# A change to a kernel

A Trainium2 kernel in raw Bass. Each change is traced through the code before it is run; then its result is given, and at the end why.

## The inputs

From the reference program:

~~~python
kernel_name = 'mk_cond_seq_d4_seqx_r8_e497c7'
~~~

The reference program's inputs, by name, type and shape:

~~~text
x: float32 [4, 256, 128]
cond_1024: float32 [4, 128]
mask_BxSxSx11_ik0: int32 [4, 256, 256, 11]
L0_cond_W_mod: float32 [128, 768]
L0_cond_b_mod: float32 [768]
L0_cond_W_qkv: float32 [128, 3072]
L0_cond_W_out: float32 [1024, 128]
L0_cond_b_out: float32 [128]
L0_cond_W1: float32 [128, 512]
L0_cond_b1: float32 [512]
L0_cond_W2: float32 [512, 128]
L0_cond_b2: float32 [128]
L1_cond_W_self: float32 [128, 256]
L1_cond_b_self: float32 [128]
L1_cond_w_bias: float32 [11]
L1_cond_b_bias: float32 []
L1_cond_Wq: float32 [2, 128, 128]
L1_cond_bq: float32 [2, 128]
L1_cond_Wk: float32 [2, 128, 128]
L1_cond_bk: float32 [2, 128]
L1_cond_Wout: float32 [2, 16, 8, 128]
L1_cond_bout: float32 [2, 128]
L2_cond_ln_g: float32 [128]
L2_cond_ln_b: float32 [128]
L2_cond_Wg: float32 [128, 128]
L2_cond_bg: float32 [128]
L2_cond_Wb: float32 [128, 128]
L2_cond_bb: float32 [128]
L2_cond_Wqkv: float32 [384, 128]
L2_cond_bqkv: float32 [384]
L2_cond_Wp: float32 [128, 128]
L2_cond_bp: float32 [128]
L2_cond_W1: float32 [512, 128]
L2_cond_b1: float32 [512]
L2_cond_W2: float32 [128, 512]
L2_cond_b2: float32 [128]
L3_cond_Wqkv: float32 [128, 384]
L3_cond_Wproj: float32 [128, 128]
L3_cond_bproj: float32 [128]
L3_cond_W1: float32 [128, 512]
L3_cond_b1: float32 [512]
L3_cond_W2: float32 [512, 128]
L3_cond_b2: float32 [128]
L3_cond_g1: float32 [128]
L3_cond_be1: float32 [128]
L3_cond_g2: float32 [128]
L3_cond_be2: float32 [128]
L3_cond_Wada: float32 [128, 768]
L3_cond_bada: float32 [768]
~~~

## The kernel

This version passes the check below. Parts that the changes do not touch are left out, as marked.

~~~python
import math
from contextlib import ExitStack
import concourse.bass as bass
from concourse import mybir
ALU = mybir.AluOpType
ACT = mybir.ActivationFunctionType
AX_X = mybir.AxisListType.X
F32 = mybir.dt.float32
BF16 = mybir.dt.bfloat16
I32 = mybir.dt.int32
B, T, D = 4, 256, 128
ROOMS = 2
H_ROOMS = 3
NT = T // 128
H = 16
DH0 = 64
DH = D // H
FF = 512
FC = FF // 128
NG, NL = 20, 11
NEG = -9000000000000000.0
MASKED = -1.0e30
EPS = 1e-5
W0_COLS = dict(mod=6 * D, v=H * DH0, out=8 * D, w1=FF, w2=FF)
W1_COLS = dict(self_v=D, self_q=D, q=2 * D, k=2 * D, out=2 * D)
W2_COLS = dict(gamma=D, beta=D, q=D, k=D, v=D)
W3_COLS = dict(q=D, k=D, v=D, w1=FF, w2=FF, ada=6 * D)
VEC_COLS = dict(mods=14, b_out0=1, b2_0=1, b1_0=4, b_self=1, bq1=2, bk1=2, bout1=2,
                ln_g=1, ln_b=1, bq2=1, bk2=1, bp=1, bproj=1, b2_3=1, b1_3=4, g1=1, be1=1, g2=1, be2=1, cond=4)
def columns(widths):
    at, out = 0, {}
    for name, n in widths.items():
        out[name] = (at, at + n)
        at += n
    return out, at
W0_AT, W0_N = columns(W0_COLS)
W1_AT, W1_N = columns(W1_COLS)
W2_AT, W2_N = columns(W2_COLS)
W3_AT, W3_N = columns(W3_COLS)
VEC_AT, VEC_N = columns(VEC_COLS)
(SC0A, SH0A, G0A, GB0A, SC0B, SH0B, G0B, GB0B, SC2, SH2, G2, GB2,
 SC3A, SH3A, G3A, GB3A, SC3B, SH3B, G3B, GB3B) = range(20)
MODS = 20
POOLF = ACTF = DVEF = True
GH = 4
GROUPS = H // GH
ST_LAG = GH + 2
PV_LAG = ST_LAG + 2
O_LAG = PV_LAG + 1
STEPS = H + O_LAG + 1
PT_RING = 3
EXP_LN_SET = "natural_log_exp_and_others"
GELU_SET = "gelu_and_others"
PARTS = 3
SLOTS = PARTS * PARTS
HEADS_PER_O = {0: 2, 2: 4, 3: 4}
EXP_SCALE = {0: float(DH0) ** -0.5, 2: 1.0, 3: float(DH) ** -0.5}
L1_UNITS = 2 * NT
L1_LAG = 5
ATTENTIONS = [(layer, b) for layer in (0, 2, 3) for b in range(B)]
HEAVY = [phase for layer, b in ATTENTIONS for phase in ([("gv", b)] if layer == 0 else []) + [("attention", layer, b)]]
def before(layer, b):
    return [("norm", "0a", b)] if layer == 0 else [("norm", f"{layer}a", b), ("qkv", layer, b)]
def after(layer, b):
    return {0: [("norm", "0b", b), ("mlp", 0, b), ("layer1", b)], 2: [("norm", "2b", b)],
            3: [("norm", "3b", b), ("mlp", 3, b)]}[layer]
LIGHT = before(0, 0) + before(0, 1) + [("edges", b) for b in range(B)]
for _n, _a in enumerate(ATTENTIONS):
    LIGHT += before(*ATTENTIONS[_n + ROOMS]) if _n + ROOMS < len(ATTENTIONS) else []
    LIGHT += [("project", *_a)] + after(*_a)
FM_TICK = 5
Y_TICK = 2
TICKS = dict(norm=FM_TICK + 2, edges=8, gv=H // 2 + 2 * NT + 1, attention=2 * STEPS, project=2, mlp=Y_TICK + 2, layer1=7 + L1_UNITS + L1_LAG + 1, qkv=5)
STACK_TICKS = 18
LIGHT_TICKS = 1
U_BASE = {a: H * n for n, a in enumerate(ATTENTIONS)}
G_BASE = {a: GROUPS * n for n, a in enumerate(ATTENTIONS)}
O_BASE = {a: sum(H // HEADS_PER_O[x[0]] for x in ATTENTIONS[:n]) for n, a in enumerate(ATTENTIONS)}
NORMS = [p for p in LIGHT if p[0] == "norm"]
NORMS_TO_H = [p for p in NORMS if p[1] != "2b"]
X_UPDATES = [p for p in LIGHT if p[0] in ("project", "mlp", "layer1") or p[:2] == ("norm", "2b")]
QKVS = [p for p in LIGHT if p[0] == "qkv"]
MLPS = [p for p in LIGHT if p[0] == "mlp"]
def x_before(phase):
    earlier = [p for p in LIGHT[:LIGHT.index(phase)] if p in X_UPDATES and p[-1] == phase[-1]]
    return X_UPDATES.index(earlier[-1]) + 1 if earlier else 0
def x_after(*phase):
    return X_UPDATES.index(phase) + 1
def h_after(name, b):
    return NORMS_TO_H.index(("norm", name, b)) + 1
def mT_step_of(group):
    return GH * (group + 1) + 1
SCORE_TICKS = 2 * H - 1
def schedule():
    order, ticks, ended = [], {}, {}
    step = 0
    def tick(phase):
        order[-1][phase in LIGHT].append(phase)
        ticks[phase] = ticks.get(phase, 0) + 1
        if ticks[phase] == TICKS[phase[0]]:
            ended[phase] = step
    def can_start(phase):
        name, *args = phase
        if name == "gv":
            return ("norm", "0a", *args) in ended
        if name == "attention":
            layer, b = args
            n = ATTENTIONS.index((layer, b))
            if n >= ROOMS and ("project", *ATTENTIONS[n - ROOMS]) not in ended:
                return False
            return ticks.get(("gv", b), 0) >= 2 if layer == 0 else ended.get(("qkv", layer, b), step) + STACK_TICKS <= step
        if name == "project":
            return ("attention", *args) in ended
        if name == "norm" and args[0] == "0a":
            return args[1] < H_ROOMS or ("attention", 0, args[1] - H_ROOMS) in ended
        if name == "qkv":
            return ticks.get(("attention", *ATTENTIONS[ATTENTIONS.index(tuple(args)) - ROOMS]), 0) > SCORE_TICKS
        return True
    while len(ended) < len(HEAVY) + len(LIGHT):
        order.append(([], []))
        last = None
        for phase in HEAVY:
            if phase not in ended and (phase in ticks or (can_start(phase) and (
                    last is None or last[0] == "gv" or ticks.get(last, 0) > SCORE_TICKS))):
                tick(phase)
            last = phase
        for _ in range(LIGHT_TICKS):
            phase = next((p for p in LIGHT if p not in ended), None)
            if phase and (phase in ticks or can_start(phase)):
                tick(phase)
        step += 1
    return order
def walk(phases, light_first=False):
    going = {}
    for heavy, light in SCHEDULE:
        for phase in light + heavy if light_first else heavy + light:
            if phase not in going:
                name, *args = phase
                going[phase] = phases[name](*args) if name in phases else iter(())
            next(going[phase], None)
def mT_step(i):
    return next((g for g in range(GROUPS) if mT_step_of(g) == i), None)
SCHEDULE = schedule()
def s_plan():
    plan = []
    def gv(b):
        for n in range(H // 2):
            plan.append(("G", n, b))
            yield
        for t in range(NT):
            for name in ("V by act", "V by dve"):
                plan.append((name, t, b))
                yield
    def attention(*a):
        for i in range(STEPS):
            if i < H:
                plan.append(("s", U_BASE[a] + i))
            yield
            if mT_step(i) is not None:
                plan.append(("mT", G_BASE[a] + mT_step(i)))
            yield
    walk(dict(gv=gv, attention=attention))
    return plan
S_PLAN = s_plan()
S_BANK_OF = {key: n % 2 for n, key in enumerate(S_PLAN)}
def o_at(layer, i):
    v, n = i - O_LAG, HEADS_PER_O[layer]
    return v // n if 0 <= v < H and v % n == n - 1 else None
def work_plan():
    plan = []
    def norm(name, b):
        plan.append(("tok", name, b))
        for _ in range(FM_TICK):
            yield
        plan.append(("fm", name, b))
        yield
    def project(layer, b):
        plan.append(("proj", layer, b))
        yield
    def mlp(layer, b):
        plan.extend(("ff", layer, c, b) for c in range(2))
        for _ in range(Y_TICK):
            yield
        plan.append(("y", layer, b))
        yield
    def layer1(b):
        plan.append(("nz", b))
        yield
        yield
        plan.append(("sf", b))
        yield
        yield
        plan.extend([("q1", b), ("k1", b)])
        yield
        plan.append(("v1", b))
        yield
        yield
        for i in range(L1_UNITS + L1_LAG):
            if 0 <= i - 5 < L1_UNITS:
                plan.append(("y1", i - 5, b))
            if i < L1_UNITS:
                plan.append(("s1", i, b))
            if 0 <= i - 4 < L1_UNITS:
                plan.append(("wT", i - 4, b))
            yield
    def qkv(layer, b):
        plan.extend([("qk", layer, b), ("v", layer, b)])
        yield
    walk(dict(norm=norm, project=project, mlp=mlp, layer1=layer1, qkv=qkv))
    return {key: n for n, key in enumerate(plan)}
WORK = work_plan()
def cond_seq_kernel(nc, x_t, adj, w0, wqk0, w1, w2, w3, wp2, wproj3, vecs, rows, out_t):
    with ExitStack() as ctx:
        def sb(name, shape, dt=F32):
            return ctx.enter_context(nc.sbuf_tensor(name, shape, dt))
        def sem(name):
            return ctx.enter_context(nc.semaphore(name))
        w0s = sb("w0s", [128, W0_N])
        w1s = sb("w1s", [128, W1_N])
        w2s = sb("w2s", [128, W2_N])
        w3s = sb("w3s", [128, W3_N])
        wpad = {2: sb("wp2s", [128, 4, D]), 3: sb("wproj3s", [128, 4, D])}
        vec = sb("vec", [128, VEC_N])
        bv2 = sb("bv2", [128, D])
        wbias = sb("wbias", [128, NL + 1])
        a0 = sb("a0", [128, H, D])
        ident = sb("ident", [128, 128])
        identb = sb("identb", [128, 128], BF16)
        ones = sb("ones", [128, 64])
        eps = sb("eps", [128, 1])
        lnd = sb("lnd", [128, 1])
        zero = sb("zero", [128, 1])
        sel = sb("sel", [128, GH, 128], BF16)
        mask_qk = sb("mask_qk", [128, 128], BF16)
        mask_kq = sb("mask_kq", [128, 128], BF16)
        mask1 = sb("mask1", [128, H, NG])
        mask2 = sb("mask2", [128, 4, D])
        silu = sb("silu", [128, 3, B])
        raw = sb("raw", [128, 14, B])
        mods_all = sb("mods_all", [128, MODS, B])
        qw_all = sb("qw_all", [1, B, D])
        bq1s = sb("bq1s", [128, 2])
        bout1 = sb("bout1", [128, 1])
        xT = sb("xT", [128, B, T])
        xb = sb("xb", [128, B, T])
        keep1 = sb("keep1", [128, B, 2, NT * NG])
        bias1 = sb("bias1", [128, B, 2, NT * NG])
        hT0 = sb("hT0", [128, H_ROOMS, T])
        hTb = sb("hTb", [128, H_ROOMS, T], BF16)
        big = sb("big", [128, ROOMS, H * T])
        gT = big[:, :, :].rearrange("p r (h t) -> p r h t", h=H)
        stacks = big[:, :, :].bitcast(BF16).rearrange("p r (s h t) -> p r s h t", s=2, h=H)
        room = sb("room", [128, ROOMS, NT * H * DH0])
        wqk0s = room[0:DH0, :, :].rearrange("p s (h n) -> p s h n", h=H)
        v0 = room[:, :, :].rearrange("p r (t n) -> p r t n", t=NT)
        room3 = sb("room3", [128, ROOMS, H * T // 2])
        gTb = room3[:, :, :].bitcast(BF16).rearrange("p r (h t) -> p r h t", h=H)
        parts = room3[:, :, 0:3 * T].bitcast(BF16).rearrange("p r (n s t) -> p r n s t", s=2, n=PARTS)
        rest = room3[:, :, 3 * T:5 * T].rearrange("p r (s t) -> p r s t", s=2)
        oT = sb("oT", [128, ROOMS, 8, T])
        vpad = sb("vpad", [128, H_ROOMS, NT, H, 32])
        adj_s = sb("adj_s", [128, ROOMS, 2, NT, NG * NL], I32)
        hL = sb("hL", [128, T])
        stats = sb("stats", [128, NT, 6])
        mv = sb("mv", [128, NT, 2])
        lnv = sb("lnv", [128, NT])
        rstd = sb("rstd", [128, NT])
        xn = sb("xn", [128, NT, 128])
        room5 = sb("room5", [128, FC * T])
        ff = room5[:, :].rearrange("p (c t) -> p c t", c=FC)
        vbd = room5[:, :].rearrange("p (d c n) -> p d c n", d=2, c=4)
        wT = sb("wT", [128, 2, 4 * D])
# ... lines 273 to 278 left out
        cond1 = sb("cond1", [128, 2, NT * NG])
# ... lines 280 to 293 left out
        psum = ctx.enter_context(nc.psum_tensor("psum", [128, 8, 512], F32))
        S_BANK, ST_BANK, O_BANK, W_BANK = 0, 2, 4, 6
        scratch = nc.dram_tensor("scratch", [ROOMS, PARTS, 2, D, T], BF16).ap()
# ... lines 297 to 308 left out
        def col(at, name, i=0, n=1):
            return vec[:, VEC_AT[name][0] + i:VEC_AT[name][0] + i + n]
        with nc.Block() as block:
# ... lines 312 to 328 left out
            def _(pool):
                done = [0]
                def step(ins):
                    done[0] += 1
                    ins.then_inc(consts_step, 1)
                    pool.wait_ge(consts_step, done[0])
                nc.gpsimd.memset(wpad[2][:], 0.0).then_inc(pads_zero, 1)
                nc.gpsimd.memset(wpad[3][:], 0.0).then_inc(pads_zero, 1)
                step(nc.gpsimd.memset(ident[:], 0.0))
                step(nc.gpsimd.affine_select(out=ident[:], in_=ident[:], compare_op=ALU.not_equal, fill=1.0, base=0,
                                             pattern=[[-1, 128]], channel_multiplier=1))
                nc.gpsimd.tensor_copy(identb[:], ident[:]).then_inc(consts, 1)
                step(nc.gpsimd.memset(sel[:], 0.0))
                for part in range(2):
                    step(nc.gpsimd.affine_select(out=sel[:], in_=sel[:], compare_op=ALU.not_equal, fill=1.0,
                                                 base=-GH * part, pattern=[[-1, GH], [0, 128]], channel_multiplier=1))
                step(nc.gpsimd.memset(mask_qk[:], 0.0))
                step(nc.gpsimd.memset(mask_kq[:], 0.0))
                step(nc.gpsimd.affine_select(out=mask_qk[:], in_=mask_qk[:], compare_op=ALU.is_ge, fill=MASKED, base=0,
                                             pattern=[[-1, 128]], channel_multiplier=1))
                step(nc.gpsimd.affine_select(out=mask_kq[:], in_=mask_kq[:], compare_op=ALU.is_ge, fill=MASKED, base=0,
                                             pattern=[[1, 128]], channel_multiplier=-1))
                step(nc.gpsimd.memset(mask1[:], 1.0))
                step(nc.gpsimd.affine_select(out=mask1[:], in_=mask1[:], compare_op=ALU.is_ge, fill=0.0, base=0,
                                             pattern=[[-DH, H], [0, NG]], channel_multiplier=1))
                step(nc.gpsimd.affine_select(out=mask1[:], in_=mask1[:], compare_op=ALU.is_ge, fill=0.0, base=DH - 1,
                                             pattern=[[DH, H], [0, NG]], channel_multiplier=-1))
                m2v = mask2[:, :, :].rearrange("p c (h g) -> p c h g", g=DH)
                step(nc.gpsimd.memset(mask2[:], 1.0))
                step(nc.gpsimd.affine_select(out=m2v, in_=m2v, compare_op=ALU.is_ge, fill=0.0, base=0,
                                             pattern=[[128, 4], [-32, H], [0, DH]], channel_multiplier=1))
                step(nc.gpsimd.affine_select(out=m2v, in_=m2v, compare_op=ALU.is_ge, fill=0.0, base=31,
                                             pattern=[[-128, 4], [32, H], [0, DH]], channel_multiplier=-1))
                nc.gpsimd.memset(m2[:], 0.0)
# ... lines 363 to 370 left out
            def _(act):
                act.wait_ge(weights_in, 16 * 16)
                nc.scalar.activation(silu[:, 0, :], col(0, "cond", 0, B), ACT.Exp, scale=-1.0).then_inc(act_exp_c, 1)
                for n in range(4):
                    act.wait_ge(a0_full, n + 1)
                    nc.scalar.copy(a0[:, 4 * n:4 * n + 4, :], psum[:, n % 2, :]).then_inc(a0_free, 1)
            @block.vector
            def _(dve):
                done = [0]
                def step(ins):
                    done[0] += 1
                    ins.then_inc(setup_step, 1)
                    dve.wait_ge(setup_step, done[0])
                dve.wait_ge(weights_in, 16 * 16)
                dve.wait_ge(act_exp_c, 1)
                step(nc.vector.tensor_scalar(silu[:, 1, :], silu[:, 0, :], 1.0, None, ALU.add))
                step(nc.vector.reciprocal(silu[:, 2, :], silu[:, 1, :]))
                nc.vector.tensor_tensor(silu[:, 0, :], silu[:, 2, :], col(0, "cond", 0, B), ALU.mult).then_inc(silu_ready, 1)
                dve.wait_ge(mods_full, 1)
                bm = col(0, "mods", 0, 14)
                step(nc.vector.tensor_tensor(raw[:, :, :], psum[:, 2, 0:14 * B].rearrange("p (c b) -> p c b", b=B),
                                             bm.unsqueeze(2).broadcast_to([128, 14, B]), ALU.add))
                def mod(i):
                    return mods_all[:, i, :]
                def block_mods(base, sc, sh, gate, bias):
                    nc.vector.tensor_scalar(mod(base), raw[:, sc, :], 1.0, None, ALU.add)
                    nc.vector.tensor_copy(mod(base + 1), raw[:, sh, :])
                    nc.vector.tensor_copy(mod(base + 2), raw[:, gate, :])
                    step(nc.vector.tensor_scalar(mod(base + 3), raw[:, gate, :], bias, None, ALU.mult))
                block_mods(SC0A, 1, 0, 2, col(0, "b_out0"))
                block_mods(SC0B, 4, 3, 5, col(0, "b2_0"))
                block_mods(SC3A, 7, 6, 8, col(0, "bproj"))
                block_mods(SC3B, 10, 9, 11, col(0, "b2_3"))
                for sc, g, be in ((SC3A, "g1", "be1"), (SC3B, "g2", "be2")):
                    step(nc.vector.scalar_tensor_tensor(out=mod(sc + 1), in0=mod(sc), scalar=col(0, be), in1=mod(sc + 1),
                                                        op0=ALU.mult, op1=ALU.add))
                    step(nc.vector.tensor_scalar(mod(sc), mod(sc), col(0, g), None, ALU.mult))
                nc.vector.tensor_scalar(mod(SC2), raw[:, 12, :], col(0, "ln_g"), None, ALU.mult)
                nc.vector.scalar_tensor_tensor(out=mod(SH2), in0=raw[:, 12, :], scalar=col(0, "ln_b"), in1=raw[:, 13, :],
                                               op0=ALU.mult, op1=ALU.add)
                step(nc.vector.memset(mod(G2), 1.0))
                step(nc.vector.tensor_scalar(mod(GB2), mod(G2), col(0, "bp"), None, ALU.mult))
                nc.vector.tensor_scalar(bq1s[:], col(0, "bq1", 0, 2), float(DH) ** -0.5, None, ALU.mult)
                nc.vector.tensor_tensor(bout1[:], col(0, "bout1", 0), col(0, "bout1", 1), ALU.add)
# ... lines 415 to 479 left out
        adjw_ready = sem("adjw_ready")
        cond_step = sem("cond_step")
        nz_ready = sem("nz_ready")
        sf_ready = sem("sf_ready")
# ... lines 484 to 498 left out
        def slot(key):
            return WORK[key] % 2
        def bank(key):
            return psum[:, W_BANK + slot(key), :]
        def wait_full(eng, key):
            eng.wait_ge(work_full[slot(key)], WORK[key] // 2 + 1)
        read_by = {}
        in_order = list(WORK)
        def wait_free(pe, key):
            if WORK[key] >= 2:
                signal, value = read_by[in_order[WORK[key] - 2]]
                pe.wait_ge(signal, value)
        def s_bank(*key):
            return psum[:, S_BANK + S_BANK_OF[key], :]
        def wait_s_bank_free(pe, *key):
            at = S_PLAN.index(key)
            if at >= 2:
                kind, n, *b = S_PLAN[at - 2]
                reader, of_batch = {"s": (max_done, 0), "mT": (mT_ready, 0), "G": (g_ready, H // 2),
                                    "V by act": (v_by_act, NT), "V by dve": (v_by_dve, NT)}[kind]
                pe.wait_ge(reader, n + 1 + (of_batch * b[0] if b else 0))
        def mod(i, b):
            return mods_all[:, i, b:b + 1]
        with nc.Block() as block:
            @block.sync
            def _(sp):
                for b in range(B):
                    sp.dma_start(xT[:, b, :], x_t[b]).then_inc(x_loaded[b], 16)
                for b in range(B):
                    if b >= ROOMS:
                        sp.wait_ge(cond_step, 7 * (b - ROOMS) + 4)
                    for n in range(NT):
                        nodes = slice(n * 128, (n + 1) * 128)
# ... lines 532 to 558 left out
            def _(pool):
                zeros = [0]
                latest = {}
                def attention(layer, b):
                    q0 = 128 if layer == 3 else 0
                    for i in range(STEPS):
# ... lines 565 to 574 left out
                        n = i - H - ST_LAG
                        if layer == 0 and b >= B - ROOMS and n >= 0:
                            for signal, value in latest.items():
                                pool.wait_ge(signal, value)
# ... lines 579 to 585 left out
                def layer1(b):
# ... lines 587 to 589 left out
                    for i in range(L1_UNITS + 4):
                        if i < L1_UNITS:
                            pool.wait_ge(aff_masked, first + i + 1)
                            if i == 0:
                                pool.wait_ge(cond_step, 7 * (b + 1))
                            t, d = i // 2, i % 2
                            bias = bias1[:, b, d, t * NG:(t + 1) * NG].unsqueeze(1).broadcast_to([128, H, NG])
# ... lines 597 to 615 left out
                        yield
                walk(dict(attention=attention, layer1=layer1), light_first=POOLF)
            @block.scalar
            def _(act):
                def norm(name, b):
                    n = NORMS.index(("norm", name, b))
                    yield
                    yield
                    act.wait_ge(mv_ready, NT * (n + 1))
                    nc.scalar.activation(lnv[:], mv[:, :, 1], ACT.Ln, bias=eps[:, 0:1]
                                         ).then_inc(lnv_ready, 1)
                    act.wait_ge(lnv_ready, n + 1)
                    nc.scalar.activation(rstd[:], lnv[:], ACT.Exp, scale=-0.5).then_inc(rstd_ready, 1)
                def gv(b):
# ... lines 630 to 636 left out
                    for t in range(NT):
# ... lines 638 to 642 left out
                        yield
                def attention(layer, b):
                    width = NT * T if layer != 3 else T + 128
                    for i in range(STEPS):
# ... lines 647 to 672 left out
                def mlp(layer, b):
                    yield
                    nc.scalar.preload_act_table_set(GELU_SET)
                    for c in range(FC):
                        key = ("ff", layer, c // 2, b)
                        wait_full(act, key)
                        done = FC * MLPS.index(("mlp", layer, b)) + c + 1
                        nc.scalar.activation(ff[:, c, :], bank(key)[:, (c % 2) * T:(c % 2 + 1) * T], ACT.Gelu,
                                             bias=col(0, "b1_0" if layer == 0 else "b1_3", c)
                                             ).then_inc(ff_ready, 1)
                        read_by[key] = (ff_ready, done)
                    nc.scalar.preload_act_table_set(EXP_LN_SET)
# ... lines 685 to 709 left out
                            key = ("wT", w, b)
                            wait_full(act, key)
                            if w >= 2:
                                wait_full(act, ("y1", w - 2, b))
                            nc.scalar.copy(wT[:, w % 2, :], bank(key)).then_inc(wT_ready, 1)
                            read_by[key] = (wT_ready, first + w + 1)
                        yield
                def qkv(layer, b):
                    a = QKVS.index(("qkv", layer, b))
                    yield
                    act.wait_ge(s_full, U_BASE[ATTENTIONS[B + a - ROOMS]] + H)
                    if a >= ROOMS:
                        for p in range(PARTS):
                            act.wait_ge(part_in_dram[p], 16 * (a - ROOMS + 1))
                    key = ("qk", layer, b)
                    wait_full(act, key)
                    for s, name in enumerate("qk"):
                        nc.scalar.activation(parts[:, b % ROOMS, 0, s], bank(key)[:, s * T:(s + 1) * T], ACT.Identity,
                                             bias=col(0, f"b{name}2") if layer == 2 else zero[:, 0:1]
                                             ).then_inc(part1_ready, 1)
                    yield
                    yield
                    act.wait_ge(rest_ready, 2 * (a + 1))
                    nc.scalar.copy(parts[:, b % ROOMS, 1], rest[:, b % ROOMS]).then_inc(part2_ready, 1)
                nc.scalar.preload_act_table_set(EXP_LN_SET)
                walk(dict(norm=norm, gv=gv, attention=attention, mlp=mlp, layer1=layer1, qkv=qkv), light_first=ACTF)
            @block.vector
            def _(dve):
                xbs = [0]
                xb_at = [0] * B
                def residual(b, x_updates, gb):
                    if x_updates:
                        dve.wait_ge(x_ready, x_updates)
                    else:
                        dve.wait_ge(x_loaded[b], 16)
                    xbs[0] += 1
                    xb_at[b] = xbs[0]
                    nc.vector.tensor_scalar(xb[:, b], xT[:, b], mod(gb, b), None, ALU.add).then_inc(xb_ready, 1)
                def gated(key, b, gate, x_updates):
                    wait_full(dve, key)
                    dve.wait_ge(xb_ready, xb_at[b])
                    nc.vector.scalar_tensor_tensor(out=xT[:, b], in0=bank(key)[:, 0:T], scalar=mod(gate, b),
                                                   in1=xb[:, b], op0=ALU.mult, op1=ALU.add
                                                   ).then_inc(x_ready, 1)
                    read_by[key] = (x_ready, x_updates)
                def norm(name, b):
                    sc = {"0a": SC0A, "0b": SC0B, "2a": SC2, "2b": SC2, "3a": SC3A, "3b": SC3B}[name]
                    gb = {"0a": GB0A, "0b": GB0B, "2a": GB2, "2b": SH2, "3a": GB3A, "3b": GB3B}[name]
                    n = NORMS.index(("norm", name, b))
                    tok, fm = ("tok", name, b), ("fm", name, b)
                    yield
                    wait_full(dve, tok)
                    for t in range(NT):
                        nc.vector.bn_stats(stats[:, t, :], bank(tok)[:, t * 128:(t + 1) * 128]
                                           ).then_inc(stats_ready, 1)
                    for t in range(NT):
                        dve.wait_ge(stats_ready, NT * n + t + 1)
                        nc.vector.bn_aggr(mv[:, t, :], stats[:, t, :]).then_inc(mv_ready, 1)
                    yield
                    yield
                    dve.wait_ge(rstd_ready, n + 1)
                    dve.wait_ge(mv_ready, NT * (n + 1))
                    for t in range(NT):
                        nc.vector.tensor_scalar(xn[:, t, :], bank(tok)[:, t * 128:(t + 1) * 128],
                                                mv[:, t, 0:1], rstd[:, t:t + 1], ALU.subtract, ALU.mult
                                                ).then_inc(xn_ready, 1)
                    read_by[tok] = (xn_ready, NT * (n + 1))
                    residual(b, x_before(("norm", name, b)), gb)
                    for _ in range(FM_TICK - 2):
                        yield
                    wait_full(dve, fm)
                    if name == "2b":
                        dve.wait_ge(xb_ready, xb_at[b])
                        nc.vector.scalar_tensor_tensor(out=xT[:, b], in0=bank(fm)[:, 0:T], scalar=mod(sc, b),
                                                       in1=xb[:, b], op0=ALU.mult, op1=ALU.add
                                                       ).then_inc(x_ready, 1)
                        read_by[fm] = (x_ready, x_after("norm", "2b", b))
                    else:
                        if name == "0a" and b >= H_ROOMS:
                            dve.wait_ge(st_full, U_BASE[0, b - H_ROOMS] + H)
                        nc.vector.tensor_scalar(hT0[:, b % H_ROOMS] if name == "0a" else hL[:], bank(fm)[:, 0:T],
                                                mod(sc, b), mod(sc + 1, b),
                                                ALU.mult, ALU.add).then_inc(h_ready, 1)
                        read_by[fm] = (h_ready, h_after(name, b))
                    yield
                def gv(b):
                    for n in range(H // 2):
                        if b >= ROOMS and n == 0:
                            dve.wait_ge(st_full, U_BASE[0, b - ROOMS] + H)
                        dve.wait_ge(g_full, H // 2 * b + n + 1)
                        nc.vector.tensor_copy(gT[:, b % ROOMS, 2 * n:2 * n + 2], s_bank("G", n, b).rearrange(
                            "p (h t) -> p h t", h=2)).then_inc(g_ready, 1)
                        yield
                    for t in range(NT):
                        yield
                        if b >= ROOMS:
                            dve.wait_ge(pt_used, U_BASE[0, b - ROOMS] + H)
                        dve.wait_ge(v_full, 2 * (NT * b + t) + 2)
                        nc.vector.tensor_copy(v0[:, b % ROOMS, t, 512:1024], s_bank("V by dve", t, b)).then_inc(v_by_dve, 1)
                        yield
                def attention(layer, b):
                    for i in range(STEPS):
                        if i < H:
                            u = U_BASE[layer, b] + i
                            at = G_BASE[layer, b] + i // GH
                            g, j = at % 2, i % GH
                            bk = s_bank("s", u)
                            dve.wait_ge(s_full, u + 1)
                            if layer == 3:
                                nc.vector.tensor_reduce(negm[:, g, 0, j:j + 1], bk[:, 0:128], AX_X, ALU.max,
                                                        negate=True)
                                ins = nc.vector.tensor_reduce(negm[:, g, 1, j:j + 1], bk[:, 128:384], AX_X,
                                                              ALU.max, negate=True)
                            else:
                                ins = nc.vector.tensor_reduce(negm[:, g, :, j], bk.rearrange("p (q k) -> p q k", q=NT),
                                                              AX_X, ALU.max, negate=True)
                            ins.then_inc(max_done, 1)
                            if j == GH - 1:
                                dve.wait_ge(max_done, u + 1)
                                if at >= 2:
                                    dve.wait_ge(mT_full, at - 1)
                                hi, lo = m2[:, g, :, 0:GH], m2[:, g, :, GH:2 * GH]
                                nc.vector.tensor_copy(hi, negm[:, g]).then_inc(negm_hi, 1)
                                dve.wait_ge(negm_hi, at + 1)
                                nc.vector.tensor_tensor(lo, negm[:, g], hi, ALU.subtract).then_inc(m2_ready, 1)
                        yield
                        o = o_at(layer, i)
                        if o is not None:
                            c = o
                            o += O_BASE[layer, b]
                            dve.wait_ge(rden_ready, o + 1)
                            nc.vector.tensor_tensor(oT[:, b % ROOMS, c, :], psum[:, O_BANK + o % 2, 0:T],
                                                    rden[:, o % 2, :], ALU.mult).then_inc(o_done, 1)
                        yield
                def project(layer, b):
                    yield
                    gated(("proj", layer, b), b, {0: G0A, 2: G2, 3: G3A}[layer], x_after("project", layer, b))
                def mlp(layer, b):
                    for _ in range(Y_TICK + 1):
                        yield
                    gated(("y", layer, b), b, {0: G0B, 3: G3B}[layer], x_after("mlp", layer, b))
                def edges(b):
                    adj_m = [adj_s[:, b % ROOMS, d].rearrange("p i (m l) -> p (i m) l", l=NL) for d in range(2)]
                    wb = wbias[:, 0:NL].unsqueeze(1).broadcast_to([128, NT * NG, NL])
                    dve.wait_ge(adj_loaded[b], 16 * 2 * NT)
                    for d in range(2):
                        yield
                        nc.vector.tensor_tensor(adj_w[:, d], adj_m[d], wb, ALU.mult).then_inc(adjw_ready, 1)
                    for d in range(2):
                        yield
                        nc.vector.tensor_reduce(cond1[:, d], adj_m[d], AX_X, ALU.add).then_inc(cond_step, 1)
                    for d in range(2):
                        yield
                        dve.wait_ge(adjw_ready, 2 * b + d + 1)
                        nc.vector.tensor_reduce(vb1[:, d], adj_w[:, d], AX_X, ALU.add).then_inc(cond_step, 1)
                    yield
                    dve.wait_ge(cond_step, 7 * b + 4)
                    nc.vector.tensor_scalar(keep1[:, b], cond1[:], 0.0, None, ALU.is_gt).then_inc(cond_step, 1)
                    dve.wait_ge(cond_step, 7 * b + 5)
                    nc.vector.tensor_scalar(cond1[:], keep1[:, b], 1.0, -NEG, ALU.subtract, ALU.mult
                                            ).then_inc(cond_step, 1)
                    dve.wait_ge(cond_step, 7 * b + 6)
                    nc.vector.scalar_tensor_tensor(out=bias1[:, b], in0=vb1[:], scalar=wbias[:, NL:NL + 1],
                                                   in1=cond1[:], op0=ALU.add, op1=ALU.add
                                                   ).then_inc(cond_step, 1)
                    yield
                def layer1(b):
                    first = L1_UNITS * b
                    yield
                    wait_full(dve, ("nz", b))
                    nc.vector.tensor_scalar(nz[:], bank(("nz", b))[0:1, 0:T], 0.0, None, ALU.not_equal
                                            ).then_inc(nz_ready, 1)
                    read_by["nz", b] = (nz_ready, b + 1)
                    yield
                    yield
                    yield
                    dve.wait_ge(sf_ready, b + 1)
                    nc.vector.tensor_copy(sfrep[:, :, 0:NG],
                                          sfT[:, 0:NG].unsqueeze(1).broadcast_to([128, 4, NG])
                                          ).then_inc(sfrep_ready, 1)
                    nc.vector.tensor_scalar(sfb[:], sfT[:], bout1[:, 0:1], None, ALU.add
                                            ).then_inc(sfrep_ready, 1)
                    yield
                    wait_full(dve, ("k1", b))
                    for d in range(2):
                        src = bank(("k1", b))[:, d * NG:(d + 1) * NG].unsqueeze(1)
                        nc.vector.scalar_tensor_tensor(out=kbd[:, d].rearrange("p (h m) -> p h m", h=H),
                                                       in0=src.broadcast_to([128, H, NG]), scalar=col(0, "bk1", d),
                                                       in1=mask1[:], op0=ALU.add, op1=ALU.mult
                                                       ).then_inc(kbd_ready, 1)
                    read_by["k1", b] = (kbd_ready, 2 * (b + 1))
                    yield
                    wait_full(dve, ("v1", b))
                    for d in range(2):
                        src = bank(("v1", b))[:, d * D:(d + 1) * D].unsqueeze(1)
                        nc.vector.tensor_tensor(vbd[:, d], src.broadcast_to([128, 4, D]), mask2[:], ALU.mult
                                                ).then_inc(vbd_ready, 1)
                    read_by["v1", b] = (vbd_ready, 2 * (b + 1))
                    yield
                    for i in range(L1_UNITS + L1_LAG):
                        w = i - 5
                        if 0 <= w < L1_UNITS:
                            key, t = ("y1", w, b), w // 2
                            wait_full(dve, key)
                            if w < 2:
                                dve.wait_ge(sfrep_ready, 2 * (b + 1))
                            if w:
                                dve.wait_ge(y1_sum, first + w)
                            nc.vector.tensor_tensor(sfb[:, t * 128:(t + 1) * 128], bank(key)[:, 0:128],
                                                    sfb[:, t * 128:(t + 1) * 128], ALU.add).then_inc(y1_sum, 1)
                            read_by[key] = (y1_sum, first + w + 1)
                        if i < L1_UNITS:
                            t, d = i // 2, i % 2
                            wait_full(dve, ("s1", i, b))
                            keep = keep1[:, b, d, t * NG:(t + 1) * NG].unsqueeze(1).broadcast_to([128, H, NG])
                            nc.vector.tensor_tensor(aff[:, i], bank(("s1", i, b))[:, 0:H * NG].rearrange(
                                "p (h m) -> p h m", h=H), keep, ALU.mult).then_inc(aff_masked, 1)
                            read_by["s1", i, b] = (aff_masked, first + i + 1)
                        w = i - 1
                        if 0 <= w < L1_UNITS:
                            dve.wait_ge(aff_biased, first + w + 1)
                            nc.vector.tensor_reduce(amax[:, w, :], aff[:, w], AX_X, ALU.max).then_inc(amax_ready, 1)
                        w = i - 2
                        if 0 <= w < L1_UNITS:
                            dve.wait_ge(aff_exp, first + w + 1)
                            nc.vector.tensor_reduce(asum[:, w, :], aff[:, w], AX_X, ALU.add).then_inc(asum_ready, 1)
                            dve.wait_ge(asum_ready, first + w + 1)
                            nc.vector.reciprocal(arec[:, w, :], asum[:, w, :]).then_inc(arec_ready, 1)
                        yield
                    dve.wait_ge(y1_sum, first + L1_UNITS)
                    nc.vector.scalar_tensor_tensor(out=xT[:, b], in0=sfb[:], scalar=0.0, in1=xT[:, b],
                                                   op0=ALU.max, op1=ALU.add).then_inc(x_ready, 1)
                def qkv(layer, b):
                    a = QKVS.index(("qkv", layer, b))
                    qk, v = ("qk", layer, b), ("v", layer, b)
                    yield
                    yield
                    dve.wait_ge(part1_ready, 2 * (a + 1))
                    for s, name in enumerate("qk"):
                        nc.vector.scalar_tensor_tensor(out=rest[:, b % ROOMS, s], in0=bank(qk)[:, s * T:(s + 1) * T],
                                                       scalar=col(0, f"b{name}2") if layer == 2 else zero[:, 0:1],
                                                       in1=parts[:, b % ROOMS, 0, s], op0=ALU.add, op1=ALU.subtract
                                                       ).then_inc(rest_ready, 1)
                    read_by[qk] = (rest_ready, 2 * (a + 1))
                    wait_full(dve, v)
                    vroom = a % H_ROOMS
                    if a >= H_ROOMS:
                        dve.wait_ge(pt_used, U_BASE[ATTENTIONS[B + a - H_ROOMS]] + H)
                    for t in range(NT):
                        src = bank(v)[:, t * D:(t + 1) * D].rearrange("p (h d) -> p h d", h=H)
                        if layer == 2:
                            ins = nc.vector.tensor_tensor(vpad[:, vroom, t, :, 0:DH], src,
                                                          bv2[:, :].rearrange("p (h d) -> p h d", h=H), ALU.add)
                        else:
                            ins = nc.vector.tensor_copy(vpad[:, vroom, t, :, 0:DH], src)
                        ins.then_inc(vpad_ready, 1)
                    read_by[v] = (vpad_ready, NT * (a + 1))
                    yield
                    yield
                    dve.wait_ge(part2_ready, a + 1)
                    nc.vector.tensor_tensor(parts[:, b % ROOMS, 2], rest[:, b % ROOMS], parts[:, b % ROOMS, 1], ALU.subtract
                                            ).then_inc(part3_ready, 1)
                walk(dict(norm=norm, gv=gv, attention=attention, project=project, mlp=mlp, edges=edges,
                          layer1=layer1, qkv=qkv), light_first=DVEF)
            @block.tensor
            def _(pe):
                def done(ins, key):
                    ins.then_inc(work_full[slot(key)], 1)
                def norm(name, b):
                    n = NORMS.index(("norm", name, b))
                    if x_before(("norm", name, b)):
                        pe.wait_ge(x_ready, x_before(("norm", name, b)))
                    else:
                        pe.wait_ge(x_loaded[b], 16)
                    key = ("tok", name, b)
                    wait_free(pe, key)
                    for t in range(NT):
                        ins = nc.tensor.transpose(bank(key)[:, t * 128:(t + 1) * 128], xT[:, b, t * 128:(t + 1) * 128],
                                                  ident[:])
                    done(ins, key)
                    for _ in range(FM_TICK):
                        yield
                    key = ("fm", name, b)
                    wait_free(pe, key)
                    pe.wait_ge(xn_ready, NT * (n + 1))
                    for t in range(NT):
                        ins = nc.tensor.transpose(bank(key)[:, t * 128:(t + 1) * 128], xn[:, t, :], ident[:])
                    done(ins, key)
                    yield
                def gv(b):
                    pe.wait_ge(h_ready, h_after("0a", b))
# ... lines 1001 to 1007 left out
                    for t in range(NT):
                        for n, key in enumerate((("V by act", t, b), ("V by dve", t, b))):
# ... lines 1010 to 1013 left out
                            yield
                def attention(layer, b):
                    hpo = HEADS_PER_O[layer]
                    if layer != 0:
# ... lines 1018 to 1040 left out
                    def shift_rows(g):
                        wait_s_bank_free(pe, "mT", g_base + g)
                        pe.wait_ge(m2_ready, g_base + g + 1)
                        dst = s_bank("mT", g_base + g)[:, 0:T // 2].bitcast(BF16)
                        for q in range(NT):
                            ins = nc.tensor.transpose(dst[:, q * 128:(q + 1) * 128], m2[:, (g_base + g) % 2, q, :],
                                                      identb[:])
                        ins.then_inc(mT_full, 1)
# ... lines 1049 to 1072 left out
                    def values(h):
# ... lines 1074 to 1077 left out
                        at = m * (h % hpo)
                        if h == 0 and layer == 0:
                            pe.wait_ge(v_by_act, NT * (b + 1))
                            pe.wait_ge(v_by_dve, NT * (b + 1))
                        if h == 0 and layer != 0:
                            pe.wait_ge(vpad_ready, NT * (a + 1))
                        if h % hpo == 0 and o >= 2:
                            pe.wait_ge(o_done, o - 1)
                        pe.wait_ge(pt_ready, u + 1)
# ... lines 1087 to 1113 left out
                def project(layer, b):
                    chunks = H // HEADS_PER_O[layer]
                    key = ("proj", layer, b)
                    wait_free(pe, key)
                    pe.wait_ge(o_done, O_BASE[layer, b] + chunks)
                    w = (w0s[:, W0_AT["out"][0]:W0_AT["out"][1]].rearrange("p (c n) -> p c n", c=8) if layer == 0
                         else wpad[layer])
                    for c in range(chunks):
                        ins = nc.tensor.matmul(bank(key)[:, 0:T], w[:, c, :], oT[:, b % ROOMS, c, :],
                                               start=(c == 0), stop=(c == chunks - 1))
                    done(ins, key)
                    yield
# ... lines 1126 to 1148 left out
                    def w1(name, d=0):
                        at = W1_AT[name][0] + d * D
                        return w1s[:, at:at + D]
# ... lines 1152 to 1220 left out
                def qkv(layer, b):
# ... lines 1222 to 1235 left out
                    yield
                walk(dict(norm=norm, gv=gv, attention=attention, project=project, mlp=mlp, layer1=layer1, qkv=qkv))
def kernel(**inputs):
    import numpy as np
# ... lines 1240 to 1242 left out
    def pack(*blocks):
        return np.ascontiguousarray(np.concatenate(blocks, axis=1))
    def heads_out(w):
        c = w.shape[0] // 128
        return w.reshape(c, 128, w.shape[1]).transpose(1, 0, 2).reshape(128, c * w.shape[1])
    def vcols(*vectors):
        return [v.reshape(-1, 128).T for v in vectors]
# ... lines 1250 to 1278 left out
    for name, v in arrays.items():
        arrays[name] = v = np.ascontiguousarray(v)
        args[name] = nc.dram_tensor(name, v.shape, mybir.dt.from_np(v.dtype), kind="ExternalInput").ap()
    out_t = nc.dram_tensor("out_t", (B, D, T), F32, kind="ExternalOutput").ap()
# ... lines 1283 to 1286 left out
~~~

## The check

Each version is built for the chip and then run in the instruction-level simulator with its race detector on. The run must end, and the outputs must be finite and agree with the reference within bounds. A version can fail by a data race, a semaphore race, a deadlock, NaN or inf, wrong values, a read of memory that it has not written, or a refusal by the build. The simulator fills memory that was never written with NaN and refuses most reads of bytes that still belong to an earlier tile.

## Change 1, to the kernel above

~~~diff
--- before.py
+++ after.py
@@ -72,7 +72,7 @@
 Y_TICK = 2
 TICKS = dict(norm=FM_TICK + 2, edges=8, gv=H // 2 + 2 * NT + 1, attention=2 * STEPS, project=2, mlp=Y_TICK + 2, layer1=7 + L1_UNITS + L1_LAG + 1, qkv=5)
 STACK_TICKS = 18
-LIGHT_TICKS = 1
+EXTRA = 2
 U_BASE = {a: H * n for n, a in enumerate(ATTENTIONS)}
 G_BASE = {a: GROUPS * n for n, a in enumerate(ATTENTIONS)}
 O_BASE = {a: sum(H // HEADS_PER_O[x[0]] for x in ATTENTIONS[:n]) for n, a in enumerate(ATTENTIONS)}
@@ -124,7 +124,8 @@
                     last is None or last[0] == "gv" or ticks.get(last, 0) > SCORE_TICKS))):
                 tick(phase)
             last = phase
-        for _ in range(LIGHT_TICKS):
+        extra = step % EXTRA == 0 and any(p[:2] == ("attention", 0) for p in order[-1][0])
+        for _ in range(2 if extra else 1):
             phase = next((p for p in LIGHT if p not in ended), None)
             if phase and (phase in ticks or can_start(phase)):
                 tick(phase)
@@ -852,6 +853,8 @@
                     adj_m = [adj_s[:, b % ROOMS, d].rearrange("p i (m l) -> p (i m) l", l=NL) for d in range(2)]
                     wb = wbias[:, 0:NL].unsqueeze(1).broadcast_to([128, NT * NG, NL])
                     dve.wait_ge(adj_loaded[b], 16 * 2 * NT)
+                    if b:
+                        dve.wait_ge(cond_step, 7 * b)
                     for d in range(2):
                         yield
                         nc.vector.tensor_tensor(adj_w[:, d], adj_m[d], wb, ALU.mult).then_inc(adjw_ready, 1)
~~~

### Trace

1. The diff, hunk by hunk.
 - `LIGHT_TICKS = 1` becomes `EXTRA = 2`; a Python constant, no buffer touched.
 - `schedule()` gives two light ticks on even steps that hold a layer 0 attention. This reshapes `SCHEDULE`, and through it possibly `S_PLAN`, `WORK`, and every engine's issue order.
 - `edges(b)` on DVE gains a wait on `cond_step` >= `7 * b` for b > 0, before `adj_w`, `cond1` and `vb1` are rewritten.

2. Names. Only the light loop printed here uses `LIGHT_TICKS`. `order[-1][0]` is filled with heavy phases before `extra` is computed, and `p[:2] == ("attention", 0)` matches tuples such as `("attention", 0, 2)`. The phase is searched again inside the loop, so an ended phase is never ticked past `TICKS`.

3. First trips. Norm 0a,0 takes steps 0-6, gv 0 starts at 7, attention (0,0) at 8. Norm 0a,1 gets 1 tick at 7, 2 at 8, 1 at 9, 2 at 10, 1 at 11. Edges begin at 12 with two ticks.

4. Does `WORK` differ between planner and engines? Light phases still run one after another in `LIGHT` order, and `walk` calls `next` once per listed tick. PE, DVE and the plan all follow that order. `wait_free` uses `read_by[in_order[WORK[key] - 2]]`, filled while the readers are traced, so W banks keep explicit waits independent of steps.

5. Can two light ticks in one step deadlock? DVE, ACT and Pool go light first, PE heavy first. Example: DVE norm's second tick waits for "tok", which PE issues in its first; were both in one step, PE would issue it after its heavy work of that step. Layer1 already has that shape: DVE waits `("s1", i, b)` in the same tick in which PE issues it. PE heavy waits reach back: `m2_ready` for group 0 is issued at i=3 and needed at i=5; `o_done` is `o - 1`. The printed chains are acyclic. Parts of attention and layer1 are left out.

6. Project in the last step of its attention: `can_start` holds in that same step, and DVE `gated` can now be there too, ahead of DVE heavy work. PE needs all `o_done`. The last o is v=15, i=24, tick index 49; the phase ends at index 51. The o is two steps earlier, so no cycle.

7. Edges by numbers. Each room adds 2+2+3 = 7 to `cond_step`. For b=1 the new wait is 7, for b=3 it is 21; all those increments come from earlier DVE instructions. It orders the `bias1` read of `cond1` and `vb1` before their rewrite. `adj_w` reads were already covered by `7 * b + 4`. SP's wait for b=2 is 4 and b=3 is 11, both reached by edges 0 and 1. One engine increments it, so no other increment can meet the wait.

8. Other scratch with closer reuse. `stats`: `bn_aggr` of norm n is covered by the `mv_ready` wait. `xn`: DVE writes after `wait_full` of the new tok, issued on PE after the old fm; matmuls complete in program order, as the Trainium skill's TensorE page says. `rstd`: ACT waits `mv_ready` of the new norm, which comes after DVE has passed the old fm. `ff` and `vbd` share `room5`: DVE writes `vbd` after `gated` waited for y; ACT writes `ff` after a full ff, issued behind the y1 matmuls. The adds into `sfb` chain on `y1_sum`; its last read, which increments `x_ready`, is covered by the `x_ready` wait in `residual` of the next room's norm 0b, before the rewrite.

9. Does heavy overlap change? Attention (0,1) starts at 40 and ends at 91; (0,2) runs 72-123; (0,3) starts about 104. Before, light reached the end of qkv (2,0) near 137, so attention (2,0) began near 155. Now project (0,1) to qkv (2,0) is 42 ticks at about 1.5 per step, ending near 119-120. Attention (2,0) can then start near 135, when (0,3) passes 31 ticks and project (0,2) is done. This new overlap of layers 0 and 2 is the riskiest place.

10. The overlap tested. S banks: the plan and waits are rebuilt from the same schedule. `oT` rooms are 1 and 0. `room3`: ACT qkv waits `s_full` at `U_BASE[(0,2)] + H` before writing `parts`. `vpad` rooms carry `pt_used` from a=3 on. Pool's extra work at i >= 22 in attention (0,2), the stack loads and `latest` are left out. qkv was already permitted after 31 ticks, before i=22, and attention (2,0) still needs project (0,2) ended.

11. `norm` 0a,3 needs attention (0,0) ended and waits `st_full`; gv 2 and 3 wait `st_full` and `pt_used`. Those hold at any pace.

12. Weighing: no printed fault. The riskiest access is the earlier write of `parts` and the stacks beside layer 0, closed for `parts` by `act.wait_ge(s_full, U_BASE[ATTENTIONS[B + a - ROOMS]] + H)`; the tight reuse of `cond1` is closed by the added wait. The residual risk is a race in the left-out stack and Pool lines. The forecast is a pass.

Verdict before the run: it passes the check (chance of passing: 80 in 100).

### Result

The version passed the check.

## Why change 1 passed

A near version failed with a data race:

~~~text
RaceCondition: Single-core race (core 0)
WRITE(cond1) without proper synchronization with prior op READ(cond1) which is DVE instruction #87, but this WRITE is only synchronized with DVE instructions through #86.
Prior Instruction I-2779 : DVE TensorScalarPtr wait:S[cond_step]>=13 out=[dt.float32@bias1_set+80:[[320, 128], [1, 80]]] in=[dt.float32@vb1_set:[[80, 128], [1, 80]], dt.float32@wbias_set+11:[[12, 128], [1, 1]], dt.float32@cond1_set:[[80, 128], [1, 80]]] op0=AluOpType.add reverse0=False op1=AluOpType.add reverse1=False apply_transpose=False is_tensor_scalar_addr=False is_scalar_tensor_tensor=True is_tensor_tensor_scan=False negate_second_output=False  update:S[cond_step]++1
[cut]
~~~

From that version to this one:

~~~diff
--- before.py
+++ after.py
@@ -73,5 +73,5 @@
 TICKS = dict(norm=FM_TICK + 2, edges=8, gv=H // 2 + 2 * NT + 1, attention=2 * STEPS, project=2, mlp=Y_TICK + 2, layer1=7 + L1_UNITS + L1_LAG + 1, qkv=5)
 STACK_TICKS = 18
-EXTRA = 3
+EXTRA = 2
 U_BASE = {a: H * n for n, a in enumerate(ATTENTIONS)}
 G_BASE = {a: GROUPS * n for n, a in enumerate(ATTENTIONS)}
@@ -854,4 +854,6 @@
                     wb = wbias[:, 0:NL].unsqueeze(1).broadcast_to([128, NT * NG, NL])
                     dve.wait_ge(adj_loaded[b], 16 * 2 * NT)
+                    if b:
+                        dve.wait_ge(cond_step, 7 * b)
                     for d in range(2):
                         yield
~~~

The tight place is `cond1`, a single buffer for all rooms. In `edges`, tick 8 issues the `bias1` instruction that reads it; tick 4 of the next room rewrites it. The message names that pair: its reader waits `cond_step` >= 13, which is 7 * 1 + 6, so it is room 1's `bias1`, and the write belongs to room 2.

With one light tick per step the starting kernel puts room 1's `bias1` at step 29 and the rewrite at step 33. Attention (0,0) starts at step 8, so DVE's `dve.wait_ge(max_done, u + 1)` falls at steps 14, 22, 30 and 38. The one at 30 lies between, on a later DVE increment.

With `EXTRA = 3` the recount gives step 24 for `bias1` and 27 for the rewrite: no such wait falls between. The `s_full` wait at step 26 likely reaches back only to the reduce of step 22.

With `EXTRA = 2` the pace is tighter still. Room 1's `bias1` comes at step 22, before that step's `max_done` wait since DVE goes light first, and the rewrite at step 24. Room 2's `bias1` comes at step 27 and room 3's rewrite at step 30, ahead of that step's `max_done` wait, so none falls between those two. The added `dve.wait_ge(cond_step, 7 * b)` covers every pair: it waits for the previous room's last increment, the `bias1` read itself. The deciding rule comes from the message: issue order on DVE does not order the rewrite after the read. `EXTRA = 2` without the wait was not run.

On a chip. No chip run of this version is shown, and a pass in the simulator leaves that open.

The trace in hindsight. Step 7 decided it: 2+2+3 = 7 increments per room, so `7 * b` covers the last `bias1` read. It does not show why the wait matters: at the faster pace a `max_done` wait no longer falls between every `bias1` read and the next rewrite.

Step 9 is false in "ending near 119-120": 42 ticks from step 91, three per two steps, end at 118. Its "start near 135" is also off: 118 + 18 gives 136.

Steps 5, 8 and 10 lean on left-out parts of attention, layer1 and qkv; step 12 ranks `parts` above `cond1`, which the near run shows was the buffer at risk. The pass settles, for the simulator, the doubt about the stack and Pool lines.

To carry over. When a schedule change brings phases closer together, find each single buffer reused from one room to the next and check that a wait between its last read and its rewrite covers that read, since a wait from interleaved work may have been the only cover.
